# A change to a kernel

A Trainium2 kernel in raw Bass. Each change is traced through the code before it is run; then its result is given, and at the end why.

## The inputs

From the reference program:

~~~python
kernel_name = 'mk_seq_postln_d1_jaxref_r4_c37fb6'
~~~

The reference program's inputs, by name, type and shape:

~~~text
L0_attn_x: float32 [4, 2048, 256]
L0_attn_w_in: float32 [768, 256]
L0_attn_b_in: float32 [768]
L0_attn_w_out: float32 [256, 256]
L0_attn_b_out: float32 [256]
L0_attn_w1: float32 [1024, 256]
L0_attn_b1: float32 [1024]
L0_attn_w2: float32 [256, 1024]
L0_attn_b2: float32 [256]
L0_attn_ln1_g: float32 [256]
L0_attn_ln1_b: float32 [256]
L0_attn_ln2_g: float32 [256]
L0_attn_ln2_b: float32 [256]
L0_ffn_gate_W: float32 [8, 256]
L0_ffn_gate_b: float32 [8]
L0_ffn_wi_W: float32 [1024, 256]
L0_ffn_wi_b: float32 [1024]
L0_ffn_wo_W: float32 [256, 1024]
L0_ffn_wo_b: float32 [256]
L0_ffn_lora_A: float32 [8, 4, 256]
L0_ffn_lora_B: float32 [8, 1024, 4]
~~~

## The kernel

This version passes the check below. Parts that the changes do not touch are left out, as marked.

~~~python
from contextlib import ExitStack
import concourse.bass as bass
from concourse import mybir
F32 = mybir.dt.float32
F32R = mybir.dt.float32r
ALU = mybir.AluOpType
ACT = mybir.ActivationFunctionType
AX = mybir.AxisListType
P = 128
B, T, D = 4, 2048, 256
H, HD = 16, 16
STRIDE = 8
F = 1024
# ... lines 14 to 16 left out
KT = D // P
LAST = B - 1
FT = F // P
NQ = NT // STRIDE
# ... lines 21 to 24 left out
XB = 4
CT = 4
NC = NT // CT
CW = CT * P
# ... lines 29 to 31 left out
HROWS = 3 * HD
SROWS = HROWS + 2
HALF = P // 2
# ... lines 35 to 43 left out
UROWS = 3 * ER + 2
GW = 2 * (E + ER)
LAG = 2
# ... lines 47 to 53 stand in the diff
for _b in range(B):
    _beside = ([("F", _b - 1, 3)] if _b else []) + [("M", _b, 1)] + ([("M", _b - 1, 0)] if _b else []) + [("M", _b, 2), ("M", _b, 3)]
# ... lines 56 to 67 left out
def build_steps():
    steps = []
    put = steps.append
# ... lines 71 to 87 left out
    def piece(b, q, part):
        c = CHUNKS[q]
        if part == 0:
            if q + 1 < NA:
                put(("pb", b, CHUNKS[q + 1]))
            put(("pk", b, c))
            if q and CHUNKS[q - 1]:
                put(("stx", b, CHUNKS[q - 1]))
            elif q:
                put(("stq", b))
        elif part == 1:
            put(("pv", b, c, 0))
            put(("stk", b, c))
            if q + 2 < NA and (b or q != 2):
                put(("pa", b, CHUNKS[q + 2]))
            if c:
                put(("xc", b, c))
        else:
            if q + 1 < NA:
                put(("pt", b, CHUNKS[q + 1]))
            put(("pv", b, c, 1))
            put(("vx", b, c))
            if c == 0:
                put(("pq", b))
            if q and q + XB - 1 < NA:
                put(("ldx", b, CHUNKS[q + XB - 1]))
# ... lines 114 to 120 left out
        what = BLOCKS[k][0]
# ... lines 122 to 142 left out
    def projection(b):
        blocks = blocks_of("projection", b)
        todo = pieces(b)
# ... lines 146 to 159 stand in the diff
            share = [3, 2, 3, 2, 3, 2]
            twos = (10, 12, 14, 16, 17, 19)
        else:
            k = blocks[1]
            for j, s in enumerate(out_chain(b - 1)):
                extra.setdefault(j, []).extend(s)
# ... lines 166 to 171 left out
        for j in range(n):
            i = FT * blocks[0] + j
            k, f = i // FT, i % FT
            ready = k + 1
            usual = BLOCKS[ready][0] if not (b and j < FT) else None
            now = [todo.pop(0) for _ in range(min(share[j] if j < len(share) else 0, len(todo)))]
# ... lines 178 to 187 stand in the diff
            if usual == "M" and f == 7:
                put(("tn", ready, 1))
# ... lines 190 to 228 left out
    def attention(b):
# ... lines 230 to 276 left out
        for quarter in range(4 * n):
# ... lines 278 to 281 left out
            i, part = FT * blocks[0] + quarter // 4, quarter % 4
# ... lines 283 to 316 left out
    def tail(b):
# ... lines 318 to 338 left out
        chain = out_chain(b)
# ... lines 340 to 354 left out
    put(("ldx", 0, CHUNKS[0]))
    put(("lw", 0))
    put(("ldx", 0, CHUNKS[1]))
    put(("lw", 1))
# ... lines 359 to 369 stand in the diff
        attention(b)
    tail(B - 1)
    return steps
STEPS = build_steps()
COUNT = {}
_kinds = {}
for _s in STEPS:
    _kinds[_s[0]] = _kinds.get(_s[0], 0) + 1
    assert _s not in COUNT, _s
# ... lines 379 to 385 left out
for _s in STEPS:
    if _s[0] in ("l2a", "la"):
# ... lines 388 to 390 left out
for _s in STEPS:
    if _s[0] == "l2b" or (_s[0] == "lb" and BLOCKS[_s[1]][0] == "M"):
        NORMED[_s] = CT * (len(NORMED) + 1)
    elif _s[0] == "lf":
        FINAL[_s[1:]] = AT * (len(FINAL) + 1)
IN, MX, OUT, UP, DOWN, KQ = 3, 2, 4, 5, 6, 2
# ... lines 397 to 405 stand in the diff
_beside = False
for _s in STEPS:
    _w = _s[0]
    if _w == "sc":
        _beside = True
# ... lines 411 to 417 stand in the diff
    elif _w == "pt":
        _banks = [IN]
    elif _w in ("pk", "pq"):
        _banks = [KQ]
    elif _w == "pv":
        _banks = [_s[3]]
    elif _w == "mx":
        _at = 0 if _s[2] * MPP + _s[3] < EARLY and _s[3] % 2 else MX
        _banks = [_at, _at + 1]
    elif _w == "sc":
        _banks = [0, 1]
    elif _w == "at" and _s[3] == 0:
        _banks = [OUT]
    elif _w == "up" and _s[2] == 0:
        _banks = [UP]
    elif _w == "dn" and _s[1] % FT == 0:
        _banks = [DOWN + _s[2]]
# ... lines 435 to 437 left out
        for _n in _banks:
# ... lines 439 to 444 left out
_n, _m, _l = [0] * 2, [0] * XB, [0] * XB
for _s in STEPS:
# ... lines 447 to 459 left out
_n, _m = [0] * ROWS, [0] * ROWS
for _s in STEPS:
# ... lines 462 to 465 left out
    if _s[0] == "ld":
# ... lines 467 to 469 left out
        ROW_FREE[_s[1]] = (_k, 16 * _n[_k])
KCP, KCP_AT = [0] * SLOTS, {}
for _s in STEPS:
    if _s[0] == "kld":
        _k = _s[2] % SLOTS
# ... lines 475 to 484 stand in the diff
    return g
# ... lines 486 to 498 stand in the diff
    with ctx:
        top = [nc.sbuf_base]
# ... lines 501 to 520 left out
        ga = keep("ga", [P, KT, GW], F32R)
        bst = keep("bst", [UROWS, F], F32R)
        ident = keep("ident", [P, P])
        fold = keep("fold", [P, 2 * PR])
        crow = keep("crow", [P, D])
# ... lines 526 to 529 left out
        cols = keep("cols", [P, 64])
# ... lines 531 to 547 left out
        hid_at = -(-top[0] // 32) * 32
        hid = [[keep(f"hid{i}{s}", [P, CW], F32R) for s in "hl"] for i in range(RING)]
        rows_at = -(-top[0] // 32) * 32
# ... lines 551 to 558 left out
        gel_at = -(-top[0] // 32) * 32
        gel = [keep(f"gel{i}", [P, CW]) for i in range(2)]
        m0 = -(-top[0] // 32) * 32
# ... lines 562 to 583 left out
        def stage(at, limit, *items):
            tiles = []
            for name, shape in items:
                t, at = place(name, shape, F32, at)
                tiles.append(t)
            assert at <= limit, (items, at, limit)
            return tiles
# ... lines 591 to 601 stand in the diff
        xs_d = nc.dram_tensor("xs_d", [B, P, NQ, STRIDE, D], F32, kind="Internal").ap()
        y_d = nc.dram_tensor("y_d", [B, P, NQ, STRIDE, D], F32, kind="Internal").ap()
# ... lines 604 to 606 left out
        G1, G2, BIN, B1C, BINS, B1S, QB = 0, 2, 4, 10, 18, 24, 32
        wload = [sem(f"wload{i}") for i in range(13)]
        vturn = sem("vturn")
        p_const, p_ident = sem("p_const"), sem("p_ident")
        d_setup, a_setup, pe_setup = sem("d_setup"), sem("a_setup"), sem("pe_setup")
# ... lines 612 to 630 left out
        ta_done, tah_done, tal_done = sem("ta_done"), sem("tah_done"), sem("tal_done")
# ... lines 632 to 658 left out
        @block.sync
# ... lines 660 to 667 stand in the diff
                    sp.dma_start(boutr[:], rows_bc(b_out)).then_inc(wload[2], 16)
                elif part == 1:
                    sp.dma_start(nw1[:], w1.rearrange("(m p) d -> p m d", p=P)).then_inc(wload[4], 16)
                    sp.dma_start(brow[:], rows_bc(b2)).then_inc(wload[11], 16)
                    sp.wait_ge(p_const, 2 + E)
                    sp.dma_start(ones_d.rearrange("h (k n) -> (h k) n", n=T // 16), vals[0:32, 0:T // 16]).then_inc(onesw, 16)
                    sp.dma_start(lnb[:, 1, :], rows_bc(ln2_b)).then_inc(wload[10], 16)
                    sp.dma_start(nw2[:], w2.rearrange("(m p) f -> p m f", p=P)).then_inc(wload[5], 16)
                else:
                    sp.dma_start(nwo[:], wo_W.rearrange("(m p) f -> p m f", p=P)).then_inc(wload[7], 16)
                    sp.dma_start(nwi[:], wi_W.rearrange("(m p) d -> p m d", p=P)).then_inc(wload[6], 16)
                    sp.dma_start(nga[0:E], gate_W).then_inc(wload[8], 16)
                    sp.dma_start(nga[E:E + ER], lora_A.rearrange("e r d -> (e r) d")).then_inc(wload[8], 16)
                    sp.dma_start(nlb[:], lora_B.rearrange("e (p m) r -> p e m r", p=P)).then_inc(wload[9], 16)
                    sp.dma_start(wibc[:], wi_b.rearrange("(p m) -> p m", p=P)).then_inc(wload[9], 16)
                    sp.dma_start(gateb[:], rows_bc(gate_b)).then_inc(wload[12], 16)
                    sp.dma_start(wob[:], rows_bc(wo_b)).then_inc(wload[12], 16)
            def step(what, *a):
# ... lines 686 to 698 left out
                elif what == "stk":
# ... lines 700 to 707 left out
                    for m in range(KT):
                        for blk, part in enumerate((0, 1, 0)):
                            sp.dma_start(k_d[PAIRS * m:PAIRS * (m + 1), HD * blk:HD * (blk + 1), AW * c:AW * (c + 1)],
                                         kst[i][:, KT * part + m, :].bitcast(F32)).then_inc(stw[i], 16)
# ... lines 712 to 787 left out
                elif what == "ld":
# ... lines 789 to 802 left out
                    elif k:
                        sp.wait_ge(pe_setup, GROUPS - 3)
# ... lines 805 to 826 left out
        def _(pool):
            nc.gpsimd.memset(ident[:], 0.0).then_inc(p_ident, 1)
            nc.gpsimd.memset(vals[:], 1.0).then_inc(p_const, 1)
            nc.gpsimd.memset(mhalf[:], -0.5).then_inc(p_const, 1)
            for e in range(E):
                nc.gpsimd.memset(rank[:, e:e + 1], float(E - e)).then_inc(p_const, 1)
            pool.wait_ge(p_ident, 1)
            nc.gpsimd.affine_select(out=ident[:], in_=ident[:], compare_op=ALU.not_equal, fill=1.0, base=0,
                                    pattern=[[-1, P]], channel_multiplier=1).then_inc(p_ident, 1)
            pool.wait_ge(p_const, 2 + E)
            def step(what, *a):
# ... lines 838 to 843 left out
                elif what == "xc":
                    c = a[1]
                    n = N("xc", b, c)
# ... lines 847 to 850 left out
                        pool.wait_ge(xs_done, n - 2)
# ... lines 852 to 858 stand in the diff
                    pool.wait_ge(anorm_done, AT * N("pb", b, c))
                    pool.wait_ge(xc_done, n)
                    if n == 1:
                        pool.wait_ge(wload[11], 16)
                    nc.gpsimd.tensor_tensor(x_c[:], x_c[:], brow[:, None, :].to_broadcast([P, AT, D]), ALU.add).then_inc(xb_done, 1)
                elif what == "vx" and a[1]:
# ... lines 865 to 870 left out
                    nc.gpsimd.tensor_tensor(x_c[:], x_c[:], x1, ALU.add).then_inc(xs_done, 1)
# ... lines 872 to 876 left out
                elif what == "ldg":
# ... lines 878 to 880 left out
                    nc.gpsimd.tensor_tensor(x1g[:], xg[:], crow[:, None, :].to_broadcast([P, NQ, D]), ALU.add).then_inc(xgc_done, 1)
                    pool.wait_ge(xgc_done, N("ldg", b))
                    nc.gpsimd.tensor_tensor(xg[:], xg[:], brow[:, None, :].to_broadcast([P, NQ, D]), ALU.add).then_inc(xgb_done, 1)
                elif what == "opj":
# ... lines 885 to 888 left out
                    nc.gpsimd.tensor_tensor(xg[:], xg[:], x1, ALU.add).then_inc(xsg_done, 1)
# ... lines 890 to 893 left out
                elif what == "lf":
# ... lines 895 to 897 left out
                    for i in range(AT * a[1], AT * a[1] + AT):
                        nc.gpsimd.tensor_scalar(y[:, i, :], y[:, i, :], mv[:, k % 2, i, 0:1], rstd[:, k % 2, i:i + 1],
                                                ALU.subtract, ALU.mult).then_inc(final_done, 1)
# ... lines 901 to 904 left out
                elif what == "xw":
                    if N("xw", a[0]) == 1:
                        pool.wait_ge(wload[12], 32)
                    pool.wait_ge(turn_done, N("tn", a[0], 1))
                    y = rows[ROW_OF[a[0]]]
                    nc.gpsimd.tensor_tensor(y[:], y[:], wob[:, None, :].to_broadcast([P, CT, D]), ALU.add).then_inc(xw_done, 1)
# ... lines 911 to 917 left out
        def _(act):
            def group(k):
                    what, i = SG[k]
                    at = bank_of(k)
                    act.wait_ge(pe_setup, k + 1)
                    bank = ps[:, at, :]
                    if what == "wout":
                        nc.scalar.activation(wof[:].rearrange("p k d -> p (k d)"), bank, ACT.Copy).then_inc(a_setup, 1)
# ... lines 926 to 932 stand in the diff
                        nc.scalar.activation(wa[0][:, i, 512:1024], bank, ACT.Copy, scale=cols[:, G1 + i:G1 + i + 1]
                                             ).then_inc(a_setup, 1)
                    elif what in ("upM", "upF"):
                        kt, half = i // 2, i % 2
                        s = cols[:, G2 + kt:G2 + kt + 1] if what == "upM" else 1.0
                        nc.scalar.activation(wup[what[2]][0][:, kt, 512 * half:512 * half + 512], bank, ACT.Copy,
                                             scale=s).then_inc(a_setup, 1)
                    elif what in ("dnM", "dnF"):
                        nc.scalar.activation(wdn[what[2]][0][:, 2 * i:2 * i + 2, :].rearrange("p k d -> p (k d)"), bank,
                                             ACT.Copy).then_inc(a_setup, 1)
                    elif what == "ga":
                        act.wait_ge(p_const, 2 + E)
                        nc.scalar.activation(ga[:, :, 0:E + ER], ps[:, at, 0:2 * (E + ER)].rearrange(
                            "p (k n) -> p k n", k=KT), ACT.Copy).then_inc(a_setup, 1)
# ... lines 947 to 961 stand in the diff
                    act.wait_ge(ta_done, n)
# ... lines 963 to 966 left out
                    nc.scalar.activation(xt[(n - 1) % 2][0][:].rearrange("p k n -> p (k n)"), ps[:, IN, :],
                                         ACT.Copy).then_inc(tah_done, 1)
                elif what == "pk":
# ... lines 970 to 975 stand in the diff
                        act.wait_ge(score_done, N("sc", b - 1, PAIRS - 1, KK - 1))
                    for m in range(KT):
                        nc.scalar.activation(kst[i][:, m, :], ps[:, KQ, AW * m:AW * (m + 1)],
                                             ACT.Identity, bias=cols[:, BIN + KT + m:BIN + KT + m + 1]).then_inc(kh_done, 1)
                elif what == "vx":
                    c = a[1]
                    act.wait_ge(vmm_done, N("vx", b, c))
# ... lines 983 to 986 left out
                    nc.scalar.activation(
                        vals[:, AT * c * H * VW:AT * (c + 1) * H * VW].rearrange("p (h v) -> p h v", v=VW)[:, :, 0:HD],
                        ps[:, 0:2, 0:D].rearrange("p t (h v) -> p t h v", v=HD), ACT.Copy).then_inc(vcp_done, 1)
# ... lines 990 to 995 stand in the diff
                    for m in range(KT):
                        nc.scalar.activation(qf[m][:], ps[:, KQ, QW * m:QW * (m + 1)], ACT.Identity, scale=float(HD) ** -0.5,
                                             bias=cols[:, QB + m:QB + m + 1]).then_inc(qf_done, 1)
# ... lines 999 to 1004 left out
                elif what == "sc":
                    n = N("sc", *a)
                    act.wait_ge(score_done, n)
                    if a[1:] == (0, 0):
                        act.wait_ge(turn_done, N("tn", BLOCK_OF[("M", b, 3)], 1))
# ... lines 1010 to 1016 left out
                elif what == "tn":
                    k, part = a
                    act.wait_ge(turn_done, N("tn", k, part))
                    if k >= 2 and part == 0:
                        act.wait_ge(up_done, FT * (k - 1))
                    nc.scalar.activation(turned[k % 2][0][:, part, :], ps[:, BANK[(what, *a)], :], ACT.Copy).then_inc(turnh_done, 1)
# ... lines 1023 to 1035 left out
                elif what == "pi":
                    n = N("pi", a[0])
                    act.wait_ge(pickt_done, n)
                    if n > 1:
                        act.wait_ge(up_done, FT * (before("pi", a[0])[1] + 1))
                    nc.scalar.activation(ust[:], ps[0:UROWS, BANK[(what, *a)], :], ACT.Copy).then_inc(ust_done, 1)
                elif what == "up" and a[1] == 1:
                    i = a[0]
                    act.wait_ge(up_done, i + 1)
                    if i >= 2:
# ... lines 1046 to 1051 stand in the diff
                elif what == "ev":
                    i = a[0]
# ... lines 1054 to 1060 left out
        def _(dve):
            chain = [0]
            def link(ins, hold=True):
                chain[0] += 1
# ... lines 1065 to 1099 stand in the diff
                def third(i):
                    return lbs[:, :, ER * i:ER * i + ER].rearrange("p m (e r) -> p m e r", r=R)
                link(nc.vector.tensor_copy(third(0).bitcast(F32R), src))
                link(nc.vector.tensor_copy(lbs[:, :, ER:2 * ER], lbs[:, :, 0:ER]))
                link(nc.vector.tensor_tensor(third(2).bitcast(F32R), src, third(0), ALU.subtract))
                link(nc.vector.tensor_copy(lbs[:, :, 3 * ER].bitcast(F32R), wibc[:]))
                link(nc.vector.tensor_tensor(lbs[:, :, 3 * ER + 1].bitcast(F32R), wibc[:], lbs[:, :, 3 * ER], ALU.subtract))
            def group(k):
                what, i = SG[k]
                if what == "bst":
                    return
                dve.wait_ge(pe_setup, k + 1)
# ... lines 1112 to 1117 stand in the diff
                                                 wo[0][:].rearrange("p k d -> p (k d)"), ALU.subtract), False)
                elif what in ("qk", "vo"):
                    o = 0 if what == "qk" else 512
                    link(nc.vector.scalar_tensor_tensor(out=wa[1][:, i, o:o + 512], in0=bank, scalar=cols[:, G1 + i:G1 + i + 1],
                                                        in1=wa[0][:, i, o:o + 512], op0=ALU.mult, op1=ALU.subtract), False)
                elif what == "upM":
                    kt, o = i // 2, 512 * (i % 2)
                    link(nc.vector.scalar_tensor_tensor(out=wup["M"][1][:, kt, o:o + 512], in0=bank,
                                                        scalar=cols[:, G2 + kt:G2 + kt + 1], in1=wup["M"][0][:, kt, o:o + 512],
                                                        op0=ALU.mult, op1=ALU.subtract), False)
                elif what == "upF":
                    kt, o = i // 2, 512 * (i % 2)
                    link(nc.vector.tensor_tensor(wup["F"][1][:, kt, o:o + 512], bank, wup["F"][0][:, kt, o:o + 512],
                                                 ALU.subtract), False)
                elif what in ("dnM", "dnF"):
                    w = wdn[what[2]]
                    link(nc.vector.tensor_tensor(w[1][:, 2 * i:2 * i + 2, :].rearrange("p k d -> p (k d)"), bank,
                                                 w[0][:, 2 * i:2 * i + 2, :].rearrange("p k d -> p (k d)"), ALU.subtract), False)
                elif what == "ga":
                    link(nc.vector.tensor_tensor(
                        ga[:, :, E + ER:GW], bank[:, 0:GW].rearrange("p (k n) -> p k n", k=KT),
                        ga[:, :, 0:E + ER], ALU.subtract), False)
                    lora()
                assert chain[0] == lows(k), (k, chain[0], lows(k))
            def ln_a(k, y):
# ... lines 1143 to 1146 left out
                if k >= 2:
# ... lines 1148 to 1150 left out
                    else:
                        dve.wait_ge(norm_done, NORMED[("l2b" if what == "l2a" else "lb", blk)])
# ... lines 1153 to 1157 left out
                nc.vector.tensor_scalar(vare[:, j, :], mv[:, j, :, 1], EPS, None, ALU.add).then_inc(vare_done, 1)
            def ln_b(k, y):
                j = k % 2
                dve.wait_ge(rstd_done, k + 1)
                for i in range(CT):
                    nc.vector.tensor_scalar(y[:, i, :], y[:, i, :], mv[:, j, i, 0:1], rstd[:, j, i:i + 1],
                                            ALU.subtract, ALU.mult).then_inc(norm_done, 1)
            def pick(k, part):
                g = N("ga", k)
                if part == 0:
                    dve.wait_ge(gatec_done, g)
                    if g == 1:
                        dve.wait_ge(wload[12], 32)
# ... lines 1171 to 1192 left out
                else:
                    then(nc.vector.tensor_tensor(us[:, :, ER:2 * ER].bitcast(F32R), u2, us[:, :, 0:ER], ALU.subtract))
                    then(nc.vector.tensor_copy(us[:, :, 2 * ER:3 * ER], us[:, :, 0:ER]))
# ... lines 1196 to 1204 stand in the diff
                elif what == "pa":
                    c = a[1]
                    n = N("pa", b, c)
# ... lines 1208 to 1216 left out
                    nc.vector.tensor_scalar(avare[:, i, :], amv[:, i, :, 1], EPS, None, ALU.add).then_inc(avare_done, 1)
                elif what == "pb":
# ... lines 1219 to 1224 left out
                    for t in range(AT):
                        nc.vector.tensor_scalar(xn[t][:], xin[PLACE[c] % XB][:, t, :], amv[:, i, t, 0:1], arstd[:, i, t:t + 1],
                                                ALU.subtract, ALU.mult).then_inc(anorm_done, 1)
                elif what == "pt":
# ... lines 1229 to 1231 left out
                    nc.vector.tensor_tensor(t[1][:].rearrange("p k n -> p (k n)"), ps[:, IN, :],
                                            t[0][:].rearrange("p k n -> p (k n)"), ALU.subtract).then_inc(tal_done, 1)
                elif what == "pk":
                    n = N("pk", b, a[1])
                    i = (n - 1) % 2
                    for m in range(KT):
                        dve.wait_ge(kh_done, KT * n)
                        nc.vector.scalar_tensor_tensor(
                            out=kst[i][:, KT + m, :], in0=ps[:, KQ, AW * m:AW * (m + 1)],
                            scalar=cols[:, BIN + KT + m:BIN + KT + m + 1], in1=kst[i][:, m, :],
                            op0=ALU.add, op1=ALU.subtract).then_inc(kl_done, 1)
                elif what == "vx" and a[1]:
# ... lines 1244 to 1247 left out
                    dve.wait_ge(vcp_done, N("vx", b, c))
                    nc.vector.tensor_tensor(x1, x1, ps[:, 0:2, D:2 * D], ALU.add).then_inc(x1_done, 1)
# ... lines 1250 to 1327 left out
                elif what == "tn":
                    k, part = a
# ... lines 1330 to 1332 left out
                elif what == "sum":
# ... lines 1334 to 1340 left out
                    for h in range(2):
                        dve.wait_ge(half_done if h == 0 else down_done, FT * (k + 1))
                        part = flat(y[:, 2 * h:2 * h + 2, :])
                        nc.vector.tensor_tensor(part, part, ps[:, DOWN + h, :], ALU.add).then_inc(sum_done, 1)
# ... lines 1345 to 1351 left out
                elif what == "fa":
# ... lines 1353 to 1355 left out
                    dve.wait_ge(half_done if h == 0 else down_done, FT * (k + 1))
                    if h == 0:
                        dve.wait_ge(xw_done, N("xw", k))
                    nc.vector.tensor_tensor(flat(y), flat(y), ps[:, DOWN + h, :], ALU.add).then_inc(fsum_done, 1)
# ... lines 1360 to 1366 left out
                    nc.vector.tensor_scalar(avare[:, h, :], amv[:, h, :, 1], EPS, None, ALU.add).then_inc(fvare_done, 1)
                elif what == "fb":
# ... lines 1369 to 1371 left out
                    for t in range(AT):
                        at = AT * h + t
                        nc.vector.tensor_scalar(y[:, at, :], y[:, at, :], amv[:, h, t, 0:1], arstd[:, h, t:t + 1],
                                                ALU.subtract, ALU.mult).then_inc(fnorm_done, 1)
# ... lines 1376 to 1378 left out
        def _(pe):
            mm = nc.tensor.matmul
            def three(o, l, r, start, stop):
                mm(o, l[0], r[0], start=start, stop=False, skip_group_check=True)
                mm(o, l[0], r[1], start=False, stop=False, skip_group_check=True)
# ... lines 1384 to 1391 stand in the diff
                    if what == "wout":
                        pe.wait_ge(wload[1], 16)
                        for f in range(KT):
                            for m in range(KT):
                                last = turn(D * f + P * m, nwout[:, m, P * f:P * f + P])
                    elif what == "qk":
                        pe.wait_ge(wload[0], 16)
# ... lines 1399 to 1411 stand in the diff
                        pe.wait_ge(wload[4 if what == "upM" else 6], 16)
                        w = nw1 if what == "upM" else nwi
                        kt, half = i // 2, i % 2
                        for m in range(4):
                            last = turn(P * m, w[:, 4 * half + m, P * kt:P * kt + P])
                    elif what in ("dnM", "dnF"):
                        pe.wait_ge(wload[5 if what == "dnM" else 7], 16)
# ... lines 1419 to 1422 left out
                    elif what == "ga":
                        pe.wait_ge(wload[8], 32)
                        for m in range(KT):
                            last = turn((E + ER) * m, nga[:, P * m:P * m + P], rows=E + ER)
                    elif what == "bst":
                        pe.wait_ge(d_setup, lows(GROUPS - 3))
# ... lines 1429 to 1443 stand in the diff
                        pe.wait_ge(tal_done, N(what, *a))
                    elif what == "pk":
                        pe.wait_ge(kl_done, KT * N(what, *a))
                    elif what == "pq":
                        pe.wait_ge(qf_done, KT * N(what, *a))
                    elif what == "pv":
                        pe.wait_ge(vcp_done, N("vx", a[0], a[1]))
                        if a[1]:
                            pe.wait_ge(x1_done, N("xc", a[0], a[1]))
                    elif what == "mx":
                        pe.wait_ge(maxr_done, N(what, *a))
                    elif what == "sc":
                        pe.wait_ge(exp_done, N(what, *a))
                    elif what == "at":
                        pe.wait_ge(oraw_done, N("or", a[0], a[1]))
                    elif what == "up":
                        pe.wait_ge(act_done, a[0] + 1)
                    elif what == "dn":
                        pe.wait_ge(sum_done, 2 * (a[0] // FT) + a[1] + 1)
                    elif what == "tn":
                        pe.wait_ge(turnl_done, N(what, *a))
                    elif what == "mt":
                        pe.wait_ge(mt_done, N(what, *a))
                    elif what == "ot":
                        pe.wait_ge(otok_done, NQ * N(what, *a))
                    elif what == "ott":
                        pe.wait_ge(otl_done, N(what, *a))
                    elif what == "opj":
                        pe.wait_ge(x1g_done, N(what, *a))
                    elif what == "ga":
                        pe.wait_ge(gatec_done, N(what, *a))
                    elif what == "pi":
# ... lines 1476 to 1488 stand in the diff
                if what == "pt":
                    n = N("pt", b, a[1])
                    pe.wait_ge(anorm_done, AT * n)
                    for k in range(KT):
                        for i in range(AT):
                            last = nc.tensor.transpose(ps[:, IN, AW * k + P * i:AW * k + P * i + P], xn[i][:, P * k:P * k + P], ident[:])
                    last.then_inc(ta_done, 1)
                elif what == "pk":
# ... lines 1497 to 1504 stand in the diff
                            last = three(ps[:, KQ, AW * m:AW * (m + 1)], [w[:, k, D + P * m:D + P * m + P] for w in wa],
                                         [h[:, k, :] for h in t], m == 0 and k == 0, k == KT - 1)
                    last.then_inc(kmm_done, 1)
                elif what == "pv":
                    c, i = a[1:]
# ... lines 1510 to 1516 stand in the diff
                                     [w[:, k, 2 * D:2 * D + n] for w in wa], k == 0, k == KT - 1)
                    if i == 1:
                        last.then_inc(vmm_done, 1)
                elif what == "pq":
                    t = xt[(N("pk", b, 0) - 1) % 2]
# ... lines 1522 to 1526 left out
                elif what == "mx":
                    p, j = a[1:]
                    piece, t = j // NQ, j % NQ
                    if j == 0:
                        pe.wait_ge(kcp[p % SLOTS], KCP_AT[(b, p)])
                    for e in range(2):
                        half = slice(HALF * e, HALF * e + HROWS)
# ... lines 1534 to 1540 left out
                elif what == "sc":
# ... lines 1542 to 1544 left out
                    for i in range(2):
                        at = P * (2 * kk + i)
                        for e in range(2):
                            half = slice(HALF * e, HALF * e + SROWS)
# ... lines 1549 to 1582 left out
                elif what == "tn":
                    k, part = a
                    if BLOCKS[k][0] == "M":
                        y = x1in
                        pe.wait_ge(norm_done, NORMED[("l2b", k)])
# ... lines 1588 to 1594 left out
                    for i in range(CT):
                        last = nc.tensor.transpose(ps[:, bank, P * i:P * i + P], y[:, i, P * part:P * part + P], ident[:])
                    last.then_inc(turn_done, 1)
# ... lines 1598 to 1605 stand in the diff
                        for m in range(KT):
                            for h in range(2):
                                last = mm(ps[:, bank, GW * i:GW * i + GW], t[h][:, m, P * i:P * i + P], ga[:, m, :],
                                          start=i == 0 and m == 0 and h == 0, stop=m == KT - 1 and h == 1, skip_group_check=True)
                    last.then_inc(gate_done, 1)
                elif what == "pi":
                    pe.wait_ge(pick_done, NPICK * N("ga", *a))
                    for i in range(CT):
                        last = nc.tensor.transpose(ps[0:UROWS, bank, P * i:P * i + P], us[:, i, :], ident[:])
                    last.then_inc(pickt_done, 1)
                elif what == "up":
                    i, k = a
# ... lines 1618 to 1625 stand in the diff
                                 k == 0, w == "M" and k == KT - 1)
                    if w == "F" and k == KT - 1:
                        if f == 0:
                            pe.wait_ge(ust_done, N("pi", blk))
                        last = mm(ps[:, UP, :], bst[:, P * f:P * f + P], ust[:], start=False, stop=True, skip_group_check=True)
# ... lines 1631 to 1661 left out
~~~

## The check

Each version is built for the chip and then run in the instruction-level simulator with its race detector on. The run must end, and the outputs must be finite and agree with the reference within bounds. A version can fail by a data race, a semaphore race, a deadlock, NaN or inf, wrong values, a read of memory that it has not written, or a refusal by the build. The simulator fills memory that was never written with NaN and refuses most reads of bytes that still belong to an earlier tile.

## Change 1, to the kernel above

~~~diff
--- before.py
+++ after.py
@@ -47,7 +47,8 @@
 RING = 3
 ROWS = 3
 NPICK = 12
-FIRST, BIAS_AT, MEND, GROUPS = 6, 10, 14, 25
+FIRST, SECOND, MEND, GROUPS = 6, 10, 14, 25
+BIASES = [(0, 2), (2, 5), (5, 8)]
 CHUNKS = [2, 3, 4, 5, 6, 7, 0, 1]
 PLACE = {c: q for q, c in enumerate(CHUNKS)}
 BLOCKS, PHASE = [], []
@@ -146,14 +147,19 @@
         extra, weights = {}, {}
         if b == 0:
             k = blocks[0]
-            now = {0: (5, 6, 7), 1: (8, 9)}
-            for j in range(9):
-                piece(*todo.pop(0))
-                for g in now.get(j, ()):
-                    put(("wt", g))
-                for s in {5: [("l2a", k), ("bi", 0)], 6: [("l2b", k), ("bi", 1), ("tn", k, 0)], 7: [("tn", k, 1)],
-                          8: [("pa", b, CHUNKS[4])]}.get(j, []):
-                    put(s)
+            one, two, three, four = CHUNKS[:4]
+            for s in [("pa", b, one), ("pb", b, one), ("wt", 0), ("pt", b, one), ("vt",),
+                      ("pa", b, two), ("wt", 1), ("wt", 2), ("bs", 2), ("pb", b, two), ("cv",), ("wt", 3), ("wt", 4),
+                      ("wt", 5), ("pt", b, two), ("pv", b, one, 0), ("pv", b, one, 1), ("xc", b, one), ("bs", 1), ("bs", 0),
+                      ("vx", b, one), ("pa", b, three), ("xc", b, two), ("pk", b, one), ("stk", b, one), ("stx", b, one),
+                      ("pb", b, three), ("pv", b, two, 0), ("pv", b, two, 1), ("vx", b, two), ("l2a", k),
+                      ("wt", 6), ("pt", b, three), ("pk", b, two), ("stk", b, two), ("stx", b, two), ("ldx", b, CHUNKS[4]),
+                      ("l2b", k), ("wt", 7), ("wt", 8), ("pk", b, three), ("wt", 9), ("tn", k, 0), ("tn", k, 1),
+                      ("pv", b, three, 0), ("bi", 0), ("stk", b, three), ("xc", b, three), ("pa", b, four), ("pv", b, three, 1),
+                      ("pb", b, four), ("vx", b, three), ("ldx", b, CHUNKS[5]), ("pa", b, CHUNKS[4])]:
+                put(s)
+            todo = todo[9:]
+            extra = {0: [("bi", 1)], 1: [("bi", 2), ("wl",)]}
             weights = {0: (10, 11), 1: (12, 13)}
             for g in range(MEND, GROUPS):
                 weights[2 + g - MEND] = (g,)
@@ -178,10 +184,12 @@
             put(("up", i, 0))
             put(("up", i, 1))
             pending.append(i)
-            if now:
+            if now and (b or j):
                 piece(*now.pop(0))
             for g in weights.get(j, ()):
                 put(("wt", g))
+            if not b and j == 0:
+                put(("pt", b, CHUNKS[3]))
             if usual == "F" and f == 7:
                 put(("pi", ready))
             down(0)
@@ -359,11 +367,6 @@
     put(("ldx", 0, CHUNKS[2]))
     put(("ldx", 0, CHUNKS[3]))
     put(("lw", 2))
-    put(("pa", 0, CHUNKS[0]))
-    put(("pb", 0, CHUNKS[0]))
-    put(("pt", 0, CHUNKS[0]))
-    put(("pa", 0, CHUNKS[1]))
-    put(("setup",))
     for b in range(B):
         mine[0] = 0
         projection(b)
@@ -397,9 +400,9 @@
 ALONE = ("tn", "ga", "pi", "mt", "ot", "ott", "opj")
 def bank_of(k):
     if k < FIRST:
-        return (2, 0, 1, 3, 4, 5)[k]
+        return (7, 0, 1, 4, 5, 6)[k]
     if k < MEND:
-        return OUT + k % 4 if k < BIAS_AT else DOWN + k % 2
+        return (5, 6, IN, 5, 6, OUT, 6, OUT)[k - FIRST]
     return OUT
 BANK, EARLIER = {}, {}
 _latest = {}
@@ -411,7 +414,9 @@
     elif _w == "up" and _s[2] == 0 and PHASE[_s[1] // FT][0] != "attention":
         _beside = False
     _banks = []
-    if _w == "wt":
+    if _w == "vt":
+        _banks = [6]
+    elif _w == "wt":
         _banks = [bank_of(_s[1])]
     elif _w in ALONE:
         _banks = [UP if _beside else OUT]
@@ -475,10 +480,8 @@
         KCP[_k] += 96 if _s[2] < SLOTS else 64
         KCP_AT[_s[1:]] = KCP[_k]
 KCP = [_n // B for _n in KCP]
-COLS, BIN_DONE, CVB = 2, 9, 16
-A_SETUP = 25
 def setup_groups():
-    g = [("qk", k) for k in range(KT)] + [("wout", 0)] + [("vo", k) for k in range(KT)] + [("crow", 0)]
+    g = [("wout", 0)] + [("qk", k) for k in range(KT)] + [("vo", k) for k in range(KT)] + [("crow", 0)]
     g += [("upM", i) for i in range(4)] + [("dnM", i) for i in range(4)]
     g += [("dnF", i) for i in range(4)] + [("upF", i) for i in range(4)]
     g += [("ga", 0), ("bst", 0), ("bst", 1)]
@@ -486,13 +489,22 @@
 SG = setup_groups()
 assert len(SG) == GROUPS
 def casts(k):
-    return k + 1 + (2 <= k < 5)
+    return k + 1 + (k < FIRST - 1)
+D_AT = {}
+_n = 0
+for _s in STEPS:
+    if _s[0] == "wt" and _s[1]:
+        what = SG[_s[1]][0]
+        _n += 0 if what == "bst" else 6 if what == "ga" else 1
+    elif _s[0] == "bi":
+        _n += BIASES[_s[1]][1] - BIASES[_s[1]][0] + 1
+    elif _s[0] in ("vt", "bs", "cv", "wl"):
+        _n += {"vt": 2, "bs": 3, "cv": KT, "wl": 1}[_s[0]] + (_s == ("bs", 0))
+    else:
+        continue
+    D_AT[("wt", 0) if _s[0] == "wl" else _s] = _n
 def lows(k):
-    if k < FIRST:
-        return BIN_DONE + (1, 2, 5, 3, 4, 9)[k]
-    return D_FIRST + min(k, GROUPS - 3) - FIRST + 1 + 9 * (k >= BIAS_AT) + 5 * (k >= GROUPS - 3)
-D_FIRST = lows(FIRST - 1)
-D_SETUP = lows(GROUPS - 1)
+    return D_AT[("wt", k)]
 def attention_ffn_kernel(nc, x, w_in, b_in, w_out, b_out, w1, b1, w2, b2, ln1_g, ln1_b, ln2_g, ln2_b,
                          gate_W, gate_b, wi_W, wi_b, wo_W, wo_b, lora_A, lora_B, out):
     ctx = ExitStack()
@@ -591,11 +603,12 @@
         half_at = turned_at + (hid_at - turned_at) // 2
         nwin, nwout = stage(turned_at, half_at, ("nwin", [P, 6, D]), ("nwout", [P, KT, D]))
         nw1, = stage(half_at, hid_at, ("nw1", [P, FT, D]))
-        lnb, wof = stage(hid_at, rows_at, ("lnb", [P, 2, D]), ("wof", [P, KT, D]))
+        wof, = stage(hid_at, rows_at, ("wof", [P, KT, D]))
+        lnb, junk = stage(hid_at + 2 * 2 * 4 * CW, rows_at, ("lnb", [P, 2, D]), ("junk", [P, D]))
         nwi, = stage(rows_at + 4 * CT * D, ust_at, ("nwi", [P, FT, D]))
         nlb, nga, lbs, wibc = stage(ust_at, gel_at, ("nlb", [P, E, FT, R]), ("nga", [E + ER, D]), ("lbs", [P, FT, UROWS]),
                                     ("wibc", [P, FT]))
-        junk, cvb, boutr, vecs = stage(gel_at, m0, ("junk", [P, D]), ("cvb", [P, KT, P]), ("boutr", [P, D]), ("vecs", [18, P]))
+        cvb, boutr, vecs = stage(gel_at, m0, ("cvb", [P, KT, P]), ("boutr", [P, D]), ("vecs", [18, P]))
         nwo, nw2 = stage(wup_at, turned_at, ("nwo", [P, KT, F]), ("nw2", [P, KT, F]))
         ps = ctx.enter_context(nc.psum_tensor("ps", [P, 8, 512], F32))
         x1_d = nc.dram_tensor("x1_d", [B, P, NQ, STRIDE, D], F32, kind="Internal").ap()
@@ -660,8 +673,8 @@
         def _(sp):
             def load_weights(part):
                 if part == 0:
+                    sp.dma_start(nwout[:], w_out.rearrange("(m p) d -> p m d", p=P)).then_inc(wload[1], 16)
                     sp.dma_start(nwin[:], w_in.rearrange("(m p) d -> p m d", p=P)).then_inc(wload[0], 16)
-                    sp.dma_start(nwout[:], w_out.rearrange("(m p) d -> p m d", p=P)).then_inc(wload[1], 16)
                     for t, v, n in ((G1, ln1_g, KT), (G2, ln2_g, KT), (BIN, b_in, 6), (B1C, b1, FT)):
                         sp.dma_start(vecs[t:t + n, :], v.rearrange("(m p) -> m p", p=P)).then_inc(wload[3], 16)
                     sp.dma_start(lnb[:, 0, :], rows_bc(ln1_b)).then_inc(wload[2], 16)
@@ -852,7 +865,7 @@
                     k, v = XLOAD[(b, c)]
                     pool.wait_ge(xld[k], v)
                     if n == 1:
-                        pool.wait_ge(d_setup, D_FIRST)
+                        pool.wait_ge(d_setup, lows(5))
                     x1 = tiles_of(x1in[:])[:, :, c % 2, :] if at_first(b, c) else x1o[(n - 1) % 2][:]
                     nc.gpsimd.tensor_tensor(x1, x_c[:], crow[:, None, :].to_broadcast([P, AT, D]), ALU.add
                                             ).then_inc(xc_done, 1)
@@ -926,7 +939,7 @@
                         act.wait_ge(a_setup, casts(k) - 1)
                         nc.scalar.activation(wo[0][:].rearrange("p k d -> p (k d)"), bank, ACT.Copy).then_inc(a_setup, 1)
                     elif what == "qk":
-                        act.wait_ge(d_setup, COLS)
+                        act.wait_ge(d_setup, D_AT[("vt",)])
                         nc.scalar.activation(wa[0][:, i, 0:512], bank, ACT.Copy, scale=cols[:, G1 + i:G1 + i + 1]
                                              ).then_inc(a_setup, 1)
                     elif what == "vo":
@@ -947,15 +960,9 @@
                     elif what == "bst":
                         nc.scalar.activation(bst[:].rearrange("u (p m) -> u m p", m=FT)[:, 4 * i:4 * i + 4, :],
                                              ps[0:UROWS, at, :].rearrange("u (m p) -> u m p", p=P), ACT.Copy).then_inc(a_setup, 1)
-            def setup():
-                for k in range(FIRST - 1):
-                    group(k)
-                act.wait_ge(d_setup, BIN_DONE)
             def step(what, *a):
                 b = a[0] if a else None
-                if what == "setup":
-                    setup()
-                elif what == "wt":
+                if what == "wt":
                     group(b)
                 elif what == "pt":
                     n = N("pt", b, a[1])
@@ -970,6 +977,8 @@
                     n = N("pk", b, a[1])
                     i = (n - 1) % 2
                     act.wait_ge(kmm_done, n)
+                    if n == 1:
+                        act.wait_ge(d_setup, D_AT[("bs", 1)])
                     if n > 2:
                         act.wait_ge(stw[i], 48 * KT * ((n - 1) // 2))
                     if b and PLACE[a[1]] == 0:
@@ -990,6 +999,8 @@
                 elif what == "pq":
                     n = N("pq", b)
                     act.wait_ge(qmm_done, n)
+                    if n == 1:
+                        act.wait_ge(d_setup, D_AT[("bs", 0)])
                     if b:
                         act.wait_ge(xsgst, 16 * b)
                         act.wait_ge(x1gst, 16 * b)
@@ -1046,6 +1057,8 @@
                         act.wait_ge(lo_done, i - 1)
                     if BLOCKS[i // FT][0] == "M":
                         f = i % FT
+                        if i < len(BIASES):
+                            act.wait_ge(d_setup, D_AT[("bi", i)])
                         nc.scalar.activation(gel[i % 2][:], ps[:, UP, :], ACT.Gelu, bias=cols[:, B1C + f:B1C + f + 1]).then_inc(act_done, 1)
                     else:
                         nc.scalar.activation(gel[i % 2][:], ps[:, UP, :], ACT.Relu).then_inc(act_done, 1)
@@ -1065,35 +1078,35 @@
                 ins.then_inc(d_setup, 1)
                 if hold:
                     dve.wait_ge(d_setup, chain[0])
-            def setup():
+            def vectors():
                 dve.wait_ge(p_ident, 2)
                 link(nc.vector.tensor_tensor(fold[:], ident[:, 0:2 * PR], ident[:, 2 * PR:4 * PR], ALU.add), False)
                 dve.wait_ge(vturn, 1)
-                link(nc.vector.tensor_copy(cols[:, 0:18], ps[:, 7, 0:18]))
-                assert chain[0] == COLS
+                link(nc.vector.tensor_copy(cols[:, 0:18], ps[:, 6, 0:18]))
+            def bias_in(part):
                 dve.wait_ge(wload[0], 16)
                 dve.wait_ge(wload[2], 32)
-                for m in range(6):
+                lo, hi = KT * part, KT * part + KT
+                for m in range(lo, hi):
                     link(nc.vector.tensor_tensor_reduce(out=junk[:], in0=nwin[:, m, :], in1=lnb[:, 0, :], scale=1.0, scalar=0.0,
                                                         op0=ALU.mult, op1=ALU.add, accum_out=cols[:, BINS + m:BINS + m + 1]))
-                link(nc.vector.tensor_tensor(cols[:, BIN:BIN + 6], cols[:, BIN:BIN + 6], cols[:, BINS:BINS + 6], ALU.add))
-                assert chain[0] == BIN_DONE
-                for k in (0, 1, 3, 4, 2):
-                    group(k)
+                link(nc.vector.tensor_tensor(cols[:, BIN + lo:BIN + hi], cols[:, BIN + lo:BIN + hi], cols[:, BINS + lo:BINS + hi],
+                                             ALU.add))
+                if part == 0:
+                    link(nc.vector.tensor_scalar(cols[:, QB:QB + KT], cols[:, BIN:BIN + KT], float(HD) ** -0.5, None, ALU.mult))
+            def spread():
                 dve.wait_ge(p_const, 2 + E)
                 for k in range(KT):
                     link(nc.vector.tensor_scalar(cvb[:, k, :], vals[:, 0:P], cols[:, BIN + 4 + k:BIN + 5 + k], None, ALU.mult))
-                assert chain[0] == CVB
-                link(nc.vector.tensor_scalar(cols[:, QB:QB + KT], cols[:, BIN:BIN + KT], float(HD) ** -0.5, None, ALU.mult))
-            def biases(half):
-                if half == 0:
-                    dve.wait_ge(wload[4], 16)
-                    dve.wait_ge(wload[10], 16)
-                for m in range(4 * half, 4 * half + 4):
+            def biases(part):
+                dve.wait_ge(wload[4], 16)
+                dve.wait_ge(wload[10], 16)
+                lo, hi = BIASES[part]
+                for m in range(lo, hi):
                     link(nc.vector.tensor_tensor_reduce(out=junk[:], in0=nw1[:, m, :], in1=lnb[:, 1, :], scale=1.0, scalar=0.0,
                                                         op0=ALU.mult, op1=ALU.add, accum_out=cols[:, B1S + m:B1S + m + 1]))
-                if half == 1:
-                    link(nc.vector.tensor_tensor(cols[:, B1C:B1C + FT], cols[:, B1C:B1C + FT], cols[:, B1S:B1S + FT], ALU.add))
+                link(nc.vector.tensor_tensor(cols[:, B1C + lo:B1C + hi], cols[:, B1C + lo:B1C + hi], cols[:, B1S + lo:B1S + hi],
+                                             ALU.add))
             def lora():
                 dve.wait_ge(wload[9], 32)
                 src = nlb[:].rearrange("p e m r -> p m e r")
@@ -1112,6 +1125,7 @@
                 dve.wait_ge(a_setup, casts(k))
                 bank = ps[:, bank_of(k), :]
                 if what == "crow":
+                    dve.wait_ge(wload[2], 32)
                     link(nc.vector.tensor_tensor(crow[:], bank[:, 0:D], boutr[:], ALU.add), False)
                 elif what == "wout":
                     link(nc.vector.tensor_tensor(wo[1][:].rearrange("p k d -> p (k d)"), bank,
@@ -1196,9 +1210,15 @@
                     then(nc.vector.memset(us[:, :, 3 * ER:], 1.0))
             def step(what, *a):
                 b = a[0] if a else None
-                if what == "setup":
-                    setup()
-                elif what == "wt":
+                if what == "vt":
+                    vectors()
+                elif what == "bs":
+                    bias_in(b)
+                elif what == "cv":
+                    spread()
+                elif what == "wl":
+                    group(0)
+                elif what == "wt" and b:
                     group(b)
                 elif what == "bi":
                     biases(b)
@@ -1384,8 +1404,6 @@
                 return mm(o, l[1], r[0], start=False, stop=stop, skip_group_check=True)
             def group(k):
                     what, i = SG[k]
-                    if bank_of(k) == IN:
-                        pe.wait_ge(tal_done, 1)
                     o = ps[:, bank_of(k), :]
                     def turn(col, src, rows=P, n=P):
                         return nc.tensor.transpose(o[0:n, col:col + rows], src, ident[0:rows, 0:rows])
@@ -1399,13 +1417,13 @@
                         for m in range(4):
                             last = turn(P * m, nwin[:, m, P * i:P * i + P])
                     elif what == "vo":
-                        pe.wait_ge(a_setup, casts(2) - 1)
+                        pe.wait_ge(a_setup, casts(0) - 1)
                         for m in range(2):
                             turn(P * m, nwin[:, 4 + m, P * i:P * i + P])
                         for m in range(2):
                             last = mm(o[:, D:2 * D], nwin[:, 4 + m, P * i:P * i + P], wof[:, m, :], start=m == 0, stop=m == 1)
                     elif what == "crow":
-                        pe.wait_ge(d_setup, CVB)
+                        pe.wait_ge(d_setup, D_AT[("cv",)])
                         for m in range(KT):
                             last = mm(o[:, 0:D], cvb[:, m, :], wof[:, m, :], start=m == 0, stop=m == 1)
                     elif what in ("upM", "upF"):
@@ -1429,15 +1447,11 @@
                         for m in range(4):
                             last = turn(P * m, lbs[:, 4 * i + m, :], n=UROWS)
                     last.then_inc(pe_setup, 1)
-            def setup():
-                pe.wait_ge(wload[3], 64)
-                pe.wait_ge(p_ident, 2)
-                nc.tensor.transpose(ps[:, 7, 0:18], vecs[:], ident[0:18, 0:18]).then_inc(vturn, 1)
-                for k in range(FIRST - 1):
-                    group(k)
             def bank_free(*s):
                 for what, *a in EARLIER.get(s, []):
-                    if what == "wt":
+                    if what == "vt":
+                        pe.wait_ge(d_setup, D_AT[("vt",)])
+                    elif what == "wt":
                         pe.wait_ge(a_setup, casts(a[0]))
                         pe.wait_ge(d_setup, lows(a[0]))
                     elif what == "pt":
@@ -1476,13 +1490,14 @@
                         pe.wait_ge(ust_done, N(what, *a))
             def step(what, *a):
                 b = a[0] if a else None
-                if what == "setup":
-                    setup()
+                bank_free(what, *a)
+                if what == "vt":
+                    pe.wait_ge(wload[3], 64)
+                    nc.tensor.transpose(ps[:, 6, 0:18], vecs[:], ident[0:18, 0:18]).then_inc(vturn, 1)
                     return
-                bank_free(what, *a)
                 if what == "wt":
-                    if FIRST <= b < BIAS_AT and bank_of(b) < FIRST:
-                        pe.wait_ge(d_setup, lows(bank_of(b)))
+                    if b == 0:
+                        pe.wait_ge(p_ident, 2)
                     group(b)
                     return
                 bank = BANK.get((what, *a))
@@ -1497,8 +1512,8 @@
                     n = N("pk", b, a[1])
                     t = xt[(n - 1) % 2]
                     if n == 1:
-                        pe.wait_ge(a_setup, casts(1))
-                        pe.wait_ge(d_setup, lows(1))
+                        pe.wait_ge(a_setup, casts(2))
+                        pe.wait_ge(d_setup, lows(2))
                     pe.wait_ge(tal_done, n)
                     for m in range(KT):
                         for k in range(KT):
@@ -1510,7 +1525,7 @@
                     t = xt[(N("pk", b, c) - 1) % 2]
                     if N("pv", b, c, i) == 1:
                         pe.wait_ge(a_setup, casts(4))
-                        pe.wait_ge(d_setup, lows(2))
+                        pe.wait_ge(d_setup, lows(4))
                     n = 2 * D if c else D
                     for k in range(KT):
                         last = three(ps[:, i, 0:n], [h[:, k, P * i:P * i + P] for h in t],
@@ -1598,8 +1613,8 @@
                 elif what == "ga":
                     k = a[0]
                     if N("ga", k) == 1:
-                        pe.wait_ge(a_setup, A_SETUP)
-                        pe.wait_ge(d_setup, D_SETUP)
+                        pe.wait_ge(a_setup, casts(GROUPS - 1))
+                        pe.wait_ge(d_setup, lows(GROUPS - 1))
                     pe.wait_ge(turnl_done, N("tn", k, 1))
                     t = turned[k % 2]
                     for i in range(CT):
@@ -1618,8 +1633,8 @@
                     blk, f = i // FT, i % FT
                     w = BLOCKS[blk][0]
                     if a == (0, 0):
-                        pe.wait_ge(a_setup, casts(BIAS_AT - 1))
-                        pe.wait_ge(d_setup, lows(BIAS_AT - 1))
+                        pe.wait_ge(a_setup, casts(SECOND - 1))
+                        pe.wait_ge(d_setup, lows(SECOND - 1))
                     if f == 0:
                         pe.wait_ge(turnl_done, N("tn", blk, k))
                     last = three(ps[:, UP, :], [t[:, k, P * f:P * f + P] for t in wup[w]], [t[:, k, :] for t in turned[blk % 2]],
~~~

### Trace

1. The diff, hunk by hunk.
   - Constants: `BIAS_AT` becomes `SECOND`; `BIASES` is added.
   - `projection`: a hand-written step list for b=0, `todo[9:]`, and new `extra`.
   - First `piece` of j=0 is skipped and `pt` of chunk four is put there. The `setup` step goes.
   - `bank_of` changes to 7,0,1,4,5,6 then 5,6,IN,5,6,OUT,6,OUT; `vt` takes bank 6.
   - `wout` becomes group 0; `casts` and `lows` are rewritten and `D_AT` is added.
   - SBUF: `wof` goes to `hid_at`, `lnb` and `junk` to `hid_at`+8192.
   - SP loads `nwout` first. Pool, ACT, DVE and PE waits are renumbered; DVE gets `vt`, `bs`, `cv`, `wl`.

2. Is any step lost or doubled? `piece` for q=0..2 gives pb two/three/four, pk, pv 0/1, vx, stk and xc for one to three, stx one/two, pa three/four, pt two/three/four, ldx CHUNKS[4] and CHUNKS[5]. The list has each once, `pt` four coming at j=0. The former preamble steps and `pa` CHUNKS[4] are there too. Nothing is missing here.

3. At j=0 `share[0]` pops three pieces and the first slot is now skipped. The lines that spend the rest of `now` are left out, so whether all three are still emitted cannot be read.

4. Semaphore counts. `vectors` links 2, `bias_in` 2+1 (+1 for part 0), `spread` 2, `biases` hi-lo+1, `ga` 1+5, `wl` 1, `bst` 0. The `D_AT` loop adds the same numbers, and `("wt", 0)` gets the `wl` value. The assert `chain[0] == lows(k)` holds. For ACT, wout raises `a_setup` to 2, qk to 3 and 4, vo to 5 and 6, crow to none: `casts` gives 2,3,4,5,6,6, then `casts(6)`=7. Correct.

5. PSUM. `vt` writes bank 6; wt 5 follows and `bank_free` waits `D_AT[("vt",)]`=2. wt 1 and 2 hold banks 0 and 1; pv one 0/1 find them as earlier users. wt 8 is in IN after `pt` three (waits `tal_done`), and `pt` four finds wt 8. wt 9 leaves bank 5 for up 0. wt 0 keeps bank 7 until `wl`; the next user, dn of half 1, waits `lows(0)`. wt 10 and 12 use bank 6 as before at j=0 and 1; wt 11 and 13 use OUT, where wt 11 finds `tn` as earlier user and wt 13 finds wt 11. Each reuse has a wait, given the printed form of `bank_free`.

6. SBUF bytes. `wof` is 2048 B in hid[0]. `2*2*4*CW` = 8192 is the start of hid[2]; `lnb` 2048 + `junk` 1024 = 3072 of 4096 B. Could hid[2] be written while bi 2 reads `lnb`? ACT for i=2 waits `D_AT[("bi", 2)]` before gelu, so hid[2] comes later. hid[0] comes after up 0, which PE issues after vo and crow and which waits `lows(9)`. `cvb`, `boutr`, `vecs` take 1024+1024+512 B in gel, all read before gel[0] is written. This likely explains moving `junk`: bi 1 now comes after gelu 0, which writes gel[0].

7. `nwin`/`nwout` lie under turned[0]. `bs` reads `nwin` with held links, and PE reads `nwout` in wt 0, ahead of `tn`; then DVE does l2b and `norm_done` lets PE turn; ACT writes turned[0] only after `turn_done`. `nw1` lies in the other half, last read by bi 2 at j=1 and by the wt 9 transposes, before block 1 turns.

8. Bias columns. B1C parts are (0,2),(2,5),(5,8). i=0 waits bi 0, i=1 bi 1, i=2 bi 2; i=2 needs column 2 (bi 1), and i=5 column 5 (bi 2). BINS is 18..23, B1S 24..31, QB 32: no overlap. ACT pk waits `("bs", 1)`, ACT pq `("bs", 0)`, `cv` follows `bs` 2, and ACT qk waits `vt`.

9. Deadlock walk. DVE: pa, pb one, pt one (needs ACT pt one, after wt 0), vt, pa two, wt 1, wt 2, bs 2, pb two, cv, wt 3..5. PE's vo waits `a_setup` 1; crow waits cv, which DVE reaches before wt 3. Pool has pa two ahead of xc one, which waits `lows(5)`. DVE vx one needs xc one and ACT vx one; PE's pv one precedes both. pk one, pb three, pv two, vx two, l2a follow with producers earlier on their queues. SP reaches ldx CHUNKS[4] after stx one, and ldx CHUNKS[5] after stx two. No cycle appears.

10. The chief change: pv now precedes pk for chunks one and two, and `pv` has no `tal_done` wait; pk supplied it. For pv one, PE's `pt` two just before has `pt` one as earlier user of IN, so `pe.wait_ge(tal_done, 1)` stands. For pv two (xt[1], needing `tal_done` 2), `pt` three is only later and pk one waits 1. What covers it? `bank_free` for pv two finds pv one and waits `x1_done` 1. DVE raises that in vx one, after its `pt` two write on the same queue; and DVE `pt` two itself follows ACT's half. The Trainium skill states VectorE is a strict FIFO and the next op normally waits for the pipe to empty; its stale-read warning concerns a following op on the same engine with no wait. Between the two lie several held `bs` links, a wait on `vcp_done` and thousands of columns. The write has landed; the remaining doubt is whether the detector credits a later DVE increment with it.

11. Reuse of xt[0] by `pt` three: PE transposes after pv one and pk one, and ACT writes after `ta_done`, so both readers are finished. xt[1] by `pt` four likewise follows pv two and pk two. xn: each pb follows the previous pt.

12. Removed names (`COLS`, `A_SETUP`, `D_SETUP`, `D_FIRST`, `BIAS_AT`) have no printed leftover. ga uses `casts(24)` and `lows(24)`; pk uses group 2, pv group 4. First use of `ident` on PE waits `p_ident` 2; crow now has its own `wload[2]` wait.

13. Weighing. No certain fault was found. The riskiest new access is pv two reading xt[1], closed by `pe.wait_ge(x1_done, N("xc", a[0], a[1]))` through DVE order; a race report there is the main alternative, followed by the unseen spending of `now`. The forecast is a pass.

Verdict before the run: it passes the check (chance of passing: 73 in 100).

### Result

The version passed the check. It also gave the right result on a Trainium2 chip.

## Why change 1 passed

A near version deadlocked:

~~~text
DeadlockException: Deadlock detected!
simulate(): machine quiescent with 11 timeline(s) still parked — deadlock:
  Core 0: PE waits for DVE, DVE waits for ACT, ACT waits for PE.
  Core 0: PE is stuck at I-9001 (EventSemaphore, just before kernel.py:1611): d_setup (Sem116) is 23 and must be >= 40. DVE I-20405 (ISA, kernel.py:1106) would add 1, but comes 4 instructions after I-5516, where DVE is stuck; 29 more instructions would add to it.
  Core 0: DVE is stuck at I-5516 (TensorTensor, kernel.py:1351): turnh_done (Sem204) is 0 and must be >= 1. ACT I-2394 (Activation, kernel.py:1033) would add 1, but ACT is stuck at it; 63 more instructions would add to it.
[cut]
~~~

From that version to this one:

~~~diff
--- before.py
+++ after.py
@@ -160,5 +160,5 @@
                 put(s)
             todo = todo[9:]
-            extra = {0: [("bi", 1)], 1: [("bi", 2)], 2: [("wl",)]}
+            extra = {0: [("bi", 1)], 1: [("bi", 2), ("wl",)]}
             weights = {0: (10, 11), 1: (12, 13)}
             for g in range(MEND, GROUPS):
@@ -401,7 +401,7 @@
 def bank_of(k):
     if k < FIRST:
-        return (4, 0, 1, 5, 6, 7)[k]
+        return (7, 0, 1, 4, 5, 6)[k]
     if k < MEND:
-        return (6, 7, 5, 6)[k - FIRST] if k < SECOND else DOWN + k % 2
+        return (5, 6, IN, 5, 6, OUT, 6, OUT)[k - FIRST]
     return OUT
 BANK, EARLIER = {}, {}
@@ -416,5 +416,5 @@
     _banks = []
     if _w == "vt":
-        _banks = [7]
+        _banks = [6]
     elif _w == "wt":
         _banks = [bank_of(_s[1])]
@@ -1083,5 +1083,5 @@
                 link(nc.vector.tensor_tensor(fold[:], ident[:, 0:2 * PR], ident[:, 2 * PR:4 * PR], ALU.add), False)
                 dve.wait_ge(vturn, 1)
-                link(nc.vector.tensor_copy(cols[:, 0:18], ps[:, 7, 0:18]))
+                link(nc.vector.tensor_copy(cols[:, 0:18], ps[:, 6, 0:18]))
             def bias_in(part):
                 dve.wait_ge(wload[0], 16)
@@ -1494,5 +1494,5 @@
                 if what == "vt":
                     pe.wait_ge(wload[3], 64)
-                    nc.tensor.transpose(ps[:, 7, 0:18], vecs[:], ident[0:18, 0:18]).then_inc(vturn, 1)
+                    nc.tensor.transpose(ps[:, 6, 0:18], vecs[:], ident[0:18, 0:18]).then_inc(vturn, 1)
                     return
                 if what == "wt":
~~~

The tightest place is group 0 (`wout`). Its low half is taken late, at `("wl",)`, so its PSUM bank stays occupied from the start of the list. `bank_free` makes the bank's next user wait `pe.wait_ge(d_setup, lows(a[0]))`, and `lows(0)` is the count after `wl`.

The near version put group 0 in bank 4, which is `OUT`, where `tn` also goes while `_beside` is false. After `wt` 9 the DVE count is 2+1+1+3+2+3+3+4+4 = 23, the message's value. Reaching `wl` needs 17 more: `bi` 3+4+4, `wt` 10 to 14, and `wl`, which gives 40. PE, just before the transpose of the first `tn`, waits for 40. DVE stands at its own `tn` on `turnh_done`, ahead of `wl`. ACT's `tn` needs PE's `turn_done`. That closes the cycle.

Here `(7, 0, 1, 4, 5, 6)[k]` puts group 0 in bank 7. Bank 4 then holds group 3 (`vo` 0), whose low half precedes `tn`. Groups 11 and 13 move to `OUT`, off bank 7, and `wl` moves to j=1 so it comes before the first `dn` of half 1, whose exact place is left out. The rule that follows: a bank's release must stand ahead, in every queue, of anything that depends on its next user.

The trace in hindsight. Step 5 decided it: "wt 0 keeps bank 7 until `wl`", with `dn` of half 1 as the next user. It named the wait but did not test it for a cycle, and the walk in step 9 stopped near `l2a`, short of `tn`, `wl` and `dn`. The deadlock risk was therefore closed only in part.

Step 10 is false in "thousands of columns": between `pt` two and the `x1_done` increment, `bs` 1 and `bs` 0 process 4×256 + 6 = 1030 columns per partition.

Step 3 rested on left-out lines, as did the place of `dn` and the filling of `EARLIER` in step 5. The pass settles for the simulator that nothing deadlocks, and that the detector accepts `pv` two's read of `xt[1]`. The separate chip run gave the right result.

To carry over. When a setup step's last read of a PSUM bank is postponed, find the bank's next user and check that the postponed read comes, in its engine's queue, before anything that needs that user.
